# A change to a kernel

A Trainium2 kernel in Tile for eight cores. Each change is traced through the code before it is run; then its result is given, and at the end why.

## The inputs

From the reference program:

~~~python
kernel_name = 'mk_flamingo_gated_d1_seqx_r4_15021d'
~~~

The reference program's inputs, by name, type and shape, before any split over the cores:

~~~text
x: bfloat16 [4, 512, 512]
ctx_2048: bfloat16 [4, 512, 512]
g_xattn: bfloat16 [1]
g_ffn: bfloat16 [1]
L0_ffn_gamma: bfloat16 [512]
L0_ffn_beta: bfloat16 [512]
L0_ffn_mu: bfloat16 [512, 16, 128]
L0_ffn_scale: bfloat16 [1]
L0_ffn_W1: bfloat16 [16, 512, 128]
L0_ffn_b1: bfloat16 [16, 128]
L0_ffn_W2: bfloat16 [16, 128, 512]
L0_ffn_b2: bfloat16 [16, 512]
~~~

## The kernel

This version passes the check below.

~~~python
import concourse.tile as tile
from concourse import mybir
from concourse.libnrt import (
    PhysicalAddress,
    get_dma_mask_from_physical,
    logical_to_physical_core_id,
)
from concourse.masks import make_identity
BF = mybir.dt.bfloat16
F32 = mybir.dt.float32
ALU = mybir.AluOpType
ACT = mybir.ActivationFunctionType
AX = mybir.AxisListType
ENG = mybir.EngineType
MESH = ("core_a", "core_b")
EPS = 1e-5
MAGIC_FLOOR = 24576.0
def input_shard_spec():
    return {
        "x": (MESH, "hbm", None),
        "ctx_2048": (MESH, None, None),
        "L0_ffn_mu": (None, "hbm", None),
        "L0_ffn_W1": ("hbm", None, None),
        "L0_ffn_b1": ("hbm", None),
        "L0_ffn_W2": ("hbm", None, None),
        "L0_ffn_b2": ("hbm", None),
    }
def route(arm, rank):
    chip = arm.logical - arm.logical % 8
    phys = logical_to_physical_core_id(chip + rank, arm.node_id_4)
    pa = PhysicalAddress.from_phys(phys)
    mask = get_dma_mask_from_physical(arm.pa.phys, phys)
    return dict(pid=pa.pnc, routing_id=pa.rid, dma_engine_mask=mask)
def kernel(tc: tile.TileContext, ins: dict, outs: list) -> None:
    nc = tc.nc
    x_d, ctx_d = ins["x"], ins["ctx_2048"]
    mu_d = ins["L0_ffn_mu"]
    out = outs[0]
    V, S, G, T = nc.vector, nc.scalar, nc.gpsimd, nc.tensor
    with (
        tc.sbuf_pool(name="const", bufs=1) as cp,
        tc.sbuf_pool(name="wk", bufs=1) as wp,
        tc.psum_pool(name="ps", bufs=6) as pp,
        tc.psum_pool(name="pt", bufs=2) as ptp,
    ):
        e1s = cp.tile([128, 514], F32, name="e1s")
        e1r = cp.tile([128, 514], F32, name="e1r")
        snd = [cp.tile([128, 258], F32, name=f"snd{t}") for t in range(2)]
        rcv = [cp.tile([128, 258], F32, name=f"rcv{t}") for t in range(2)]
        yout = [cp.tile([128, 512], BF, name="yout0"), cp.tile([128, 256], BF, name="yout1"), cp.tile([128, 256], BF, name="yout2")]
        gat = [cp.tile([128, 8, 512], BF, name="gat0"), cp.tile([128, 8, 256], BF, name="gat1"), cp.tile([128, 8, 256], BF, name="gat2")]
        ctx_sb = wp.tile([128, 4, 512], BF, name="ctx_sb")
        x_sb = cp.tile([128, 2, 512], BF, name="x_sb")
        cv = ctx_d[0].rearrange("(nb p) k -> p nb k", p=128)
        nc.sync.dma_start(out=ctx_sb[:, 0:2], in_=cv[:, 0:2])
        nc.scalar.dma_start(out=x_sb[:], in_=x_d[0].rearrange("(p t) d -> p t d", t=2))
        nc.sync.dma_start(out=ctx_sb[:, 2:4], in_=cv[:, 2:4])
        sc3 = cp.tile([128, 3], BF, name="sc3")
        for i, k in enumerate(("g_xattn", "g_ffn", "L0_ffn_scale")):
            G.dma_start(out=sc3[:, i : i + 1], in_=ins[k][:].partition_broadcast(128))
        gam = cp.tile([128, 512], BF, name="gam")
        bet = cp.tile([128, 512], BF, name="bet")
        nc.sync.dma_start(out=gam[:], in_=ins["L0_ffn_gamma"][:].partition_broadcast(128))
        nc.sync.dma_start(out=bet[:], in_=ins["L0_ffn_beta"][:].partition_broadcast(128))
        b1r = wp.tile([8, 128], BF, name="b1r")
        nc.sync.dma_start(out=b1r[:], in_=ins["L0_ffn_b1"][:])
        mu = cp.tile([128, 4, 1024], BF, name="mu")
        nc.sync.dma_start(out=mu[:], in_=mu_d[:].rearrange("(c p) e s -> p c (e s)", p=128))
        W1 = cp.tile([128, 4, 8, 128], BF, name="W1")
        for c in range(4):
            nc.sync.dma_start(out=W1[:, c], in_=ins["L0_ffn_W1"][:, c * 128 : (c + 1) * 128].rearrange("e p h -> p e h"))
        W2 = cp.tile([128, 8, 512], BF, name="W2")
        nc.sync.dma_start(out=W2[:], in_=ins["L0_ffn_W2"][:].rearrange("e p d -> p e d"))
        b2b = cp.tile([128, 4, 512], BF, name="b2b")
        b2r = cp.tile([1, 4, 512], BF, name="b2r")
        b2v = ins["L0_ffn_b2"][:].rearrange("(e two) d -> two e d", two=2)
        nc.sync.dma_start(out=b2r[:], in_=b2v[1:2])
        nc.sync.dma_start(out=b2b[:], in_=b2v[0].partition_broadcast(128))
        ident = cp.tile([128, 128], BF, name="ident")
        make_identity(nc, ident[:])
        ones = cp.tile([128, 128], BF, name="ones")
        G.memset(ones[:], 1.0)
        identf = cp.tile([128, 128], F32, name="identf")
        G.tensor_copy(identf[:], ident[:])
        nhalf = cp.tile([128, 8], F32, name="nhalf")
        G.memset(nhalf[:], -0.5)
        XW = cp.tile([128, 4, 8, 132], BF, name="XW")
        G.memset(XW[:, :, :, 128:129], 1.0)
        def rsqrt(o, i):
            G.tensor_tensor(o, i, nhalf[:, 0 : i.shape[-1]], ALU.pow)
        th = cp.tile([128, 2], F32, name="th")
        S.activation(th[:], sc3[:, 0:2], ACT.Tanh)
        with tc.collective(
            replica_groups=[list(range(8))],
            shared_outs=[e1r[:], rcv[0][:], rcv[1][:], gat[0][:], gat[1][:], gat[2][:]],
            sems=6,
        ) as cc:
            amw = wp.tile([128, 16], BF, name="amw")
            for g in range(2):
                V.tensor_reduce(amw[:, g * 8 : g * 8 + 8], ctx_sb[:, 2 * g : 2 * g + 2].rearrange("p a (b k) -> p (a b) k", k=128), AX.X, ALU.max, apply_absolute_value=True)
            pa = ptp.tile([16, 128], BF, name="pa", tag="pt")
            T.transpose(pa[:], amw[:], ident[:])
            amc = wp.tile([16, 1], BF, name="amc")
            V.tensor_reduce(amc[:], pa[:], AX.X, ALU.max)
            pb = pp.tile([128, 16], F32, name="pb", tag="ps")
            T.matmul(pb[:], amc[:].to_broadcast([16, 128]), ident[0:16, 0:16], start=True, stop=True)
            st = wp.tile([128, 2, 6], F32, name="st")
            mv = wp.tile([128, 2, 2], F32, name="mv")
            for t in range(2):
                V.bn_stats(st[:, t], x_sb[:, t])
                V.bn_aggr(mv[:, t], st[:, t])
            rs = wp.tile([128, 2], F32, name="rs")
            V.tensor_scalar(rs[:], mv[:, :, 1], EPS, None, ALU.add)
            rsqrt(rs[:], rs[:])
            safw = wp.tile([128, 16], F32, name="safw")
            V.tensor_scalar(safw[:], pb[:], 1e-6, None, ALU.max)
            scw = wp.tile([128, 16], F32, name="scw")
            V.reciprocal(scw[:], safw[:])
            V.tensor_scalar(scw[:], scw[:], 448.0, None, ALU.mult)
            dqw = wp.tile([128, 16], F32, name="dqw")
            V.tensor_scalar(dqw[:], safw[:], th[:, 0:1], 1.0 / 448.0, ALU.mult, ALU.mult)
            qw = wp.tile([128, 4, 512], F32, name="qw")
            pw = wp.tile([128, 4, 512], F32, name="pw")
            rw = wp.tile([128, 4, 512], BF, name="rw")
            def quant_w(nb):
                for kb in range(4):
                    i = nb * 4 + kb
                    S.activation(qw[:, nb, kb * 128 : (kb + 1) * 128], ctx_sb[:, nb, kb * 128 : (kb + 1) * 128], ACT.Copy, scale=scw[:, i : i + 1])
                S.activation(pw[:, nb], qw[:, nb], ACT.Abs, scale=1048576.0)
                V.tensor_scalar(pw[:, nb], pw[:, nb], MAGIC_FLOOR, None, ALU.max)
                V.tensor_tensor(qw[:, nb], pw[:, nb], qw[:, nb], ALU.add)
                G.tensor_tensor(rw[:, nb], pw[:, nb], qw[:, nb], ALU.subtract)
            xc = wp.tile([128, 2, 512], F32, name="xc")
            for t in range(2):
                V.tensor_scalar(xc[:, t], x_sb[:, t], mv[:, t, 0:1], None, ALU.subtract)
            quant_w(0)
            am = wp.tile([128, 8], F32, name="am")
            V.tensor_reduce(am[:], xc[:].rearrange("p a (b k) -> p (a b) k", k=128), AX.X, ALU.max, apply_absolute_value=True)
            saf = wp.tile([128, 8], F32, name="saf")
            scx = wp.tile([128, 8], F32, name="scx")
            dqx = wp.tile([128, 8], F32, name="dqx")
            for t in range(2):
                V.tensor_scalar(saf[:, t * 4 : t * 4 + 4], am[:, t * 4 : t * 4 + 4], rs[:, t : t + 1], 1e-4, ALU.mult, ALU.max)
            V.reciprocal(scx[:], saf[:])
            for t in range(2):
                V.tensor_scalar(scx[:, t * 4 : t * 4 + 4], scx[:, t * 4 : t * 4 + 4], rs[:, t : t + 1], 448.0, ALU.mult, ALU.mult)
            V.tensor_scalar(dqx[:], saf[:], 1.0 / 448.0, None, ALU.mult)
            quant_w(1)
            qx = wp.tile([128, 8, 128], F32, name="qx")
            px = wp.tile([128, 8, 128], F32, name="px")
            wx = wp.tile([128, 8, 128], F32, name="wx")
            rx = wp.tile([128, 8, 128], BF, name="rx")
            xT = wp.tile([128, 4, 256], BF, name="xT")
            xcb = xc[:].rearrange("p a (b k) -> p (a b) k", k=128)
            def quant_x(t):
                sl = slice(t * 4, t * 4 + 4)
                V.tensor_tensor(qx[:, sl], xcb[:, sl], scx[:, sl].unsqueeze(2).to_broadcast([128, 4, 128]), ALU.mult)
                S.activation(px[:, sl], qx[:, sl], ACT.Abs, scale=1048576.0)
                V.scalar_tensor_tensor(wx[:, sl], px[:, sl], MAGIC_FLOOR, qx[:, sl], ALU.max, ALU.add)
                V.scalar_tensor_tensor(rx[:, sl], px[:, sl], MAGIC_FLOOR, wx[:, sl], ALU.max, ALU.subtract)
                for i in range(t * 4, t * 4 + 4):
                    V.tensor_scalar(rx[:, i], rx[:, i], dqx[:, i : i + 1], None, ALU.mult)
                pt = ptp.tile([128, 4, 128], BF, name="ptx", tag="pt")
                for kb in range(4):
                    T.transpose(pt[:, kb], rx[:, t * 4 + kb], ident[:])
                S.activation(xT[:, :, t * 128 : (t + 1) * 128], pt[:], ACT.Copy)
            quant_w(2)
            quant_x(0)
            quant_w(3)
            wT = wp.tile([128, 4, 512], BF, name="wT")
            for kb in range(4):
                pt = ptp.tile([128, 512], BF, name="ptw", tag="pt")
                for nb in range(4):
                    T.transpose(pt[:, nb * 128 : (nb + 1) * 128], rw[:, nb, kb * 128 : (kb + 1) * 128], ident[:])
                V.tensor_tensor(
                    wT[:, kb].rearrange("p (a b) -> p a b", b=128),
                    pt[:].rearrange("p (a b) -> p a b", b=128),
                    dqw[:].rearrange("p (a b) -> p b a", b=4)[:, kb].unsqueeze(2).to_broadcast([128, 4, 128]),
                    ALU.mult,
                )
            x1 = cp.tile([128, 2, 512], F32, name="x1")
            st2 = wp.tile([128, 2, 6], F32, name="st2")
            mv2 = wp.tile([128, 2, 2], F32, name="mv2")
            r2 = wp.tile([128, 2], F32, name="r2")
            ssq = wp.tile([128, 2], F32, name="ssq")
            rn = cp.tile([128, 2], F32, name="rn")
            junk = wp.tile([128, 512], BF, name="junk")
            xg = wp.tile([128, 2, 512], F32, name="xg")
            xl = cp.tile([128, 2, 512], BF, name="xl")
            e1v = e1s[:, 0:512].bitcast(BF).rearrange("p (c n) -> p c n", c=4)
            def tile_ln(t):
                pm = pp.tile([128, 512], F32, name="pm", tag="ps")
                T.matmul(pm[:], ident[:], x_sb[:, t], start=True, stop=False)
                for kb in range(4):
                    T.matmul(pm[:], xT[:, kb, t * 128 : (t + 1) * 128], wT[:, kb], start=False, stop=kb == 3)
                V.bn_stats(st2[:, t], pm[:])
                V.bn_aggr(mv2[:, t], st2[:, t])
                V.tensor_scalar(r2[:, t : t + 1], mv2[:, t, 1:2], 1.0 + EPS, EPS * EPS, ALU.mult, ALU.add)
                rsqrt(r2[:, t : t + 1], r2[:, t : t + 1])
                V.scalar_tensor_tensor(xg[:, t], pm[:], mv2[:, t, 0:1], gam[:], ALU.subtract, ALU.mult)
                S.activation(x1[:, t], pm[:], ACT.Copy)
                V.scalar_tensor_tensor(xl[:, t], xg[:, t], r2[:, t : t + 1], bet[:], ALU.mult, ALU.add)
                S.activation(junk[:], xl[:, t], ACT.Square, accum_out=ssq[:, t : t + 1])
                V.tensor_scalar(rn[:, t : t + 1], ssq[:, t : t + 1], 1e-24, None, ALU.max)
                rsqrt(rn[:, t : t + 1], rn[:, t : t + 1])
                V.tensor_scalar(rn[:, t : t + 1], rn[:, t : t + 1], sc3[:, 2:3], None, ALU.mult)
                pt = ptp.tile([128, 4, 128], BF, name="ptn", tag="pt")
                for c in range(4):
                    T.transpose(pt[:, c], xl[:, t, c * 128 : (c + 1) * 128], ident[:])
                S.activation(e1v[:, :, t * 128 : (t + 1) * 128], pt[:], ACT.Copy)
            tile_ln(0)
            quant_x(1)
            tile_ln(1)
            V.tensor_copy(e1s[:, 512:514], rn[:])
            for arm in tc.SwitchCoreId([ENG.Pool], n=128):
                r = arm.logical % 8
                cc.remote_dma(e1r[:], e1s[:], remote_sem=cc.sems[0], **route(arm, r ^ 1))
            cc.wait_inc(cc.sems[0], 16, acquire=[e1r[:]])
            e1w = e1r[:, 0:512].bitcast(BF).rearrange("p (c n) -> p c n", c=4)
            rnp = e1r[:, 512:514]
            musq = wp.tile([128, 4, 1024], BF, name="musq")
            for c in range(4):
                S.activation(musq[:, c], mu[:, c], ACT.Square)
            pn = pp.tile([128, 8], F32, name="pn", tag="ps")
            for s in range(8):
                for c in range(4):
                    T.matmul(pn[:, s : s + 1], musq[:, c, s * 128 : (s + 1) * 128], ones[:, 0:1], start=c == 0, stop=c == 3)
            rmu = wp.tile([128, 8], F32, name="rmu")
            V.tensor_scalar(rmu[:], pn[:], 1e-24, None, ALU.max)
            rsqrt(rmu[:], rmu[:])
            rmb = wp.tile([128, 1024], F32, name="rmb")
            for g in range(2):
                pr = pp.tile([128, 4, 128], F32, name="pr", tag="ps")
                for j in range(4):
                    T.matmul(pr[:, j], rmu[:, g * 4 + j : g * 4 + j + 1].to_broadcast([128, 128]), identf[:], start=True, stop=True)
                S.activation(rmb[:, g * 512 : (g + 1) * 512], pr[:].rearrange("p a b -> p (a b)"), ACT.Copy)
            for c in range(4):
                for g in range(2):
                    sl = slice(g * 512, (g + 1) * 512)
                    (V if c < 2 else G).tensor_tensor(mu[:, c, sl], mu[:, c, sl], rmb[:, sl], ALU.mult)
            pb1 = ptp.tile([128, 8], BF, name="pb1", tag="pt")
            T.transpose(pb1[:], b1r[:], ident[0:8, 0:8])
            b1 = cp.tile([128, 8], F32, name="b1")
            V.tensor_copy(b1[:], pb1[:])
            EA = cp.tile([128, 4, 1024], BF, name="EA")
            rsum2 = wp.tile([128, 4, 2], F32, name="rsum2")
            rsum = cp.tile([128, 4], F32, name="rsum")
            def lhs(nt, c):
                return (e1v, e1w)[nt // 2][:, c, (nt % 2) * 128 : (nt % 2 + 1) * 128]
            def proj(nt):
                for g in range(2):
                    px_ = pp.tile([128, 4, 128], F32, name="pxw", tag="ps")
                    for c in range(4):
                        T.matmul(px_[:], lhs(nt, c), W1[:, c, g * 4 : g * 4 + 4], start=c == 0, stop=c == 3)
                    nc.any.tensor_copy(XW[:, nt, g * 4 : g * 4 + 4, 0:128], px_[:])
            def logits(nt):
                sc = rn[:, nt : nt + 1] if nt < 2 else rnp[:, nt - 2 : nt - 1]
                for g in range(2):
                    pl = pp.tile([128, 512], F32, name="pl", tag="ps")
                    for c in range(4):
                        T.matmul(pl[:], lhs(nt, c), mu[:, c, g * 512 : (g + 1) * 512], start=c == 0, stop=c == 3)
                    S.activation(EA[:, nt, g * 512 : (g + 1) * 512], pl[:], ACT.Exp, scale=sc, accum_out=rsum2[:, nt, g : g + 1])
            EB = cp.tile([128, 8, 512], BF, name="EB")
            def flip(s):
                pt = ptp.tile([128, 512], BF, name="ptE", tag="pt")
                for nt in range(4):
                    T.transpose(pt[:, nt * 128 : (nt + 1) * 128], EA[:, nt, s * 128 : (s + 1) * 128], ident[:])
                V.tensor_copy(EB[:, s], pt[:])
            proj(0)
            proj(1)
            logits(0)
            logits(1)
            logits(2)
            logits(3)
            gd = wp.tile([128, 1], F32, name="gd")
            S.activation(gd[:], rsum2[:, 3, 1:2], ACT.Gelu)
            proj(2)
            proj(3)
            V.tensor_tensor(rsum[:], rsum2[:, :, 0], rsum2[:, :, 1], ALU.add)
            V.tensor_copy(snd[0][:, 256:258], rsum[:, 2:4])
            hs = wp.tile([128, 8, 128], BF, name="hs")
            rcs = wp.tile([128, 8], F32, name="rcs")
            hT = cp.tile([128, 8, 128], BF, name="hT")
            so = cp.tile([128, 8, 512], BF, name="so")
            def hidden(k):
                ph = pp.tile([128, 2, 130], F32, name="ph", tag="ps")
                for j in range(2):
                    e = 2 * k + j
                    for nt in range(4):
                        T.matmul(ph[:, j, 0:129], EA[:, nt, e * 128 : (e + 1) * 128], XW[:, nt, e, 0:129], start=nt == 0, stop=nt == 3)
                V.reciprocal(rcs[:, 2 * k : 2 * k + 2], ph[:, :, 128])
                pt = ptp.tile([128, 2, 128], BF, name="pth", tag="pt")
                for j in range(2):
                    e = 2 * k + j
                    V.tensor_scalar(hs[:, e], ph[:, j, 0:128], rcs[:, e : e + 1], None, ALU.mult)
                    T.transpose(pt[:, j], hs[:, e], ident[:])
                    S.activation(hT[:, e], pt[:, j], ACT.Gelu, bias=b1[:, e : e + 1])
            def slot_out(e):
                po = pp.tile([128, 512], F32, name="po", tag="ps")
                if e % 2 == 0:
                    T.matmul(po[:], hT[:, e], W2[:, e], start=True, stop=True)
                    V.tensor_tensor(so[:, e], po[:], b2b[:, e // 2], ALU.add)
                else:
                    T.matmul(po[:], ones[0:1, 0:128], b2r[:, e // 2], start=True, stop=False)
                    T.matmul(po[:], hT[:, e], W2[:, e], start=False, stop=True)
                    S.activation(so[:, e], po[:], ACT.Copy)
            for k in range(4):
                hidden(k)
                flip(2 * k)
                flip(2 * k + 1)
            for e in range(8):
                slot_out(e)
            def combine(nt, lo=0, hi=512):
                pc = pp.tile([128, hi - lo], F32, name="pc", tag="ps")
                for s in range(8):
                    T.matmul(pc[:], EB[:, s, nt * 128 : (nt + 1) * 128], so[:, s, lo:hi], start=s == 0, stop=s == 7)
                return pc
            den = wp.tile([128, 2], F32, name="den")
            z = wp.tile([128, 2, 512], F32, name="z")
            for t in range(2):
                pc = combine(2 + t)
                nc.any.tensor_copy(snd[t][:, 0:256].bitcast(BF), pc[:])
                n = 258 if t == 0 else 256
                for arm in tc.SwitchCoreId([ENG.Pool], n=128):
                    r = arm.logical % 8
                    cc.remote_dma(rcv[t][:, 0:n], snd[t][:, 0:n], remote_sem=cc.sems[1 + t], **route(arm, r ^ 1))
            cc.wait_inc(cc.sems[1], 16, acquire=[rcv[0][:]])
            V.tensor_tensor(den[:], rsum[:, 0:2], rcv[0][:, 256:258], ALU.add)
            V.reciprocal(den[:], den[:])
            V.tensor_scalar(den[:], den[:], th[:, 1:2], None, ALU.mult)
            V.scalar_tensor_tensor(z[:, 0], rcv[0][:, 0:256].bitcast(BF), den[:, 0:1], x1[:, 0], ALU.mult, ALU.add)
            pc = combine(0)
            V.scalar_tensor_tensor(yout[0][:], pc[:], den[:, 0:1], z[:, 0], ALU.mult, ALU.add)
            cc.wait_inc(cc.sems[2], 16, acquire=[rcv[1][:]])
            V.scalar_tensor_tensor(z[:, 1], rcv[1][:, 0:256].bitcast(BF), den[:, 1:2], x1[:, 1], ALU.mult, ALU.add)
            for i in range(2):
                pc = combine(1, i * 256, i * 256 + 256)
                V.scalar_tensor_tensor(yout[1 + i][:], pc[:], den[:, 1:2], z[:, 1, i * 256 : i * 256 + 256], ALU.mult, ALU.add)
            o = out[:].rearrange("b n d -> (b n d)").rearrange("(r p t d) -> p r t d", r=8, p=128, t=2)
            parts = [o[:, :, 0, :], o[:, :, 1, 0:256], o[:, :, 1, 256:512]]
            for arm in tc.SwitchCoreId([ENG.Pool, ENG.SP], n=128):
                r = arm.logical % 8
                for i in range(3):
                    if r:
                        cc.remote_dma(gat[i][:, r], yout[i][:], remote_sem=cc.sems[3 + i], **route(arm, 0))
                    else:
                        nc.sync.dma_start(out=parts[i][:, 0], in_=yout[i][:])
                        cc.wait_inc(cc.sems[3 + i], 3 * 16 + 4 * 8, acquire=[gat[i][:]])
                        nc.sync.dma_start(out=parts[i][:, 1:8], in_=gat[i][:, 1:8])
~~~

## The check

Each version is built for the chip and then run in the instruction-level simulator with its race detector on. The run must end, and the outputs must be finite and agree with the reference within bounds. A version can fail by a data race, a semaphore race, a deadlock, NaN or inf, wrong values, a read of memory that it has not written, or a refusal by the build. The simulator fills memory that was never written with NaN and refuses most reads of bytes that still belong to an earlier tile. Tile gives a tile its slot at its first write; tiles of one tag take their slots in the order in which the code first writes them, while other ready work may be reordered; a deadlock over slots is found when the kernel is built.

## Change 1, to the kernel above

~~~diff
--- before.py
+++ after.py
@@ -18,7 +18,7 @@
 def input_shard_spec():
     return {
         "x": (MESH, "hbm", None),
-        "ctx_2048": (MESH, None, None),
+        "ctx_2048": (MESH, "hbm", None),
         "L0_ffn_mu": (None, "hbm", None),
         "L0_ffn_W1": ("hbm", None, None),
         "L0_ffn_b1": ("hbm", None),
@@ -36,36 +36,43 @@
     x_d, ctx_d = ins["x"], ins["ctx_2048"]
     mu_d = ins["L0_ffn_mu"]
     out = outs[0]
+    order = tc.manual_schedule(engines={ENG.PE, ENG.Activation, ENG.DVE, ENG.Pool})
     V, S, G, T = nc.vector, nc.scalar, nc.gpsimd, nc.tensor
     with (
         tc.sbuf_pool(name="const", bufs=1) as cp,
         tc.sbuf_pool(name="wk", bufs=1) as wp,
         tc.psum_pool(name="ps", bufs=6) as pp,
         tc.psum_pool(name="pt", bufs=2) as ptp,
+        order,
     ):
+        wTs = cp.tile([128, 4, 256], BF, name="wTs")
+        wT = cp.tile([128, 2, 4, 256], BF, name="wT")
         e1s = cp.tile([128, 514], F32, name="e1s")
         e1r = cp.tile([128, 514], F32, name="e1r")
         snd = [cp.tile([128, 258], F32, name=f"snd{t}") for t in range(2)]
         rcv = [cp.tile([128, 258], F32, name=f"rcv{t}") for t in range(2)]
         yout = [cp.tile([128, 512], BF, name="yout0"), cp.tile([128, 256], BF, name="yout1"), cp.tile([128, 256], BF, name="yout2")]
         gat = [cp.tile([128, 8, 512], BF, name="gat0"), cp.tile([128, 8, 256], BF, name="gat1"), cp.tile([128, 8, 256], BF, name="gat2")]
-        ctx_sb = wp.tile([128, 4, 512], BF, name="ctx_sb")
+        warm = wp.tile([128, 4], F32, name="warm")
+        V.memset(warm[:], 0.0)
+        ctx_sb = wp.tile([128, 2, 512], BF, name="ctx_sb")
         x_sb = cp.tile([128, 2, 512], BF, name="x_sb")
-        cv = ctx_d[0].rearrange("(nb p) k -> p nb k", p=128)
-        nc.sync.dma_start(out=ctx_sb[:, 0:2], in_=cv[:, 0:2])
+        nc.sync.dma_start(out=ctx_sb[:], in_=ctx_d[0].rearrange("(nb p) k -> p nb k", p=128))
         nc.scalar.dma_start(out=x_sb[:], in_=x_d[0].rearrange("(p t) d -> p t d", t=2))
-        nc.sync.dma_start(out=ctx_sb[:, 2:4], in_=cv[:, 2:4])
+        S.activation(warm[:, 0:1], warm[:, 1:2], ACT.Tanh)
         sc3 = cp.tile([128, 3], BF, name="sc3")
         for i, k in enumerate(("g_xattn", "g_ffn", "L0_ffn_scale")):
             G.dma_start(out=sc3[:, i : i + 1], in_=ins[k][:].partition_broadcast(128))
+        mu = cp.tile([128, 4, 1024], BF, name="mu")
+        muv = mu_d[:].rearrange("(c p) e s -> p c (e s)", p=128)
+        for c in range(2):
+            nc.sync.dma_start(out=mu[:, 2 * c : 2 * c + 2], in_=muv[:, 2 * c : 2 * c + 2])
         gam = cp.tile([128, 512], BF, name="gam")
         bet = cp.tile([128, 512], BF, name="bet")
         nc.sync.dma_start(out=gam[:], in_=ins["L0_ffn_gamma"][:].partition_broadcast(128))
         nc.sync.dma_start(out=bet[:], in_=ins["L0_ffn_beta"][:].partition_broadcast(128))
         b1r = wp.tile([8, 128], BF, name="b1r")
         nc.sync.dma_start(out=b1r[:], in_=ins["L0_ffn_b1"][:])
-        mu = cp.tile([128, 4, 1024], BF, name="mu")
-        nc.sync.dma_start(out=mu[:], in_=mu_d[:].rearrange("(c p) e s -> p c (e s)", p=128))
         W1 = cp.tile([128, 4, 8, 128], BF, name="W1")
         for c in range(4):
             nc.sync.dma_start(out=W1[:, c], in_=ins["L0_ffn_W1"][:, c * 128 : (c + 1) * 128].rearrange("e p h -> p e h"))
@@ -78,106 +85,150 @@
         nc.sync.dma_start(out=b2b[:], in_=b2v[0].partition_broadcast(128))
         ident = cp.tile([128, 128], BF, name="ident")
         make_identity(nc, ident[:])
+        nhalf = cp.tile([128, 8], F32, name="nhalf")
+        G.memset(nhalf[:], -0.5)
         ones = cp.tile([128, 128], BF, name="ones")
         G.memset(ones[:], 1.0)
         identf = cp.tile([128, 128], F32, name="identf")
         G.tensor_copy(identf[:], ident[:])
-        nhalf = cp.tile([128, 8], F32, name="nhalf")
-        G.memset(nhalf[:], -0.5)
         XW = cp.tile([128, 4, 8, 132], BF, name="XW")
         G.memset(XW[:, :, :, 128:129], 1.0)
         def rsqrt(o, i):
             G.tensor_tensor(o, i, nhalf[:, 0 : i.shape[-1]], ALU.pow)
         th = cp.tile([128, 2], F32, name="th")
-        S.activation(th[:], sc3[:, 0:2], ACT.Tanh)
         with tc.collective(
             replica_groups=[list(range(8))],
-            shared_outs=[e1r[:], rcv[0][:], rcv[1][:], gat[0][:], gat[1][:], gat[2][:]],
-            sems=6,
+            shared_outs=[wT[:], e1r[:], rcv[0][:], rcv[1][:], gat[0][:], gat[1][:], gat[2][:]],
+            sems=7,
         ) as cc:
-            amw = wp.tile([128, 16], BF, name="amw")
-            for g in range(2):
-                V.tensor_reduce(amw[:, g * 8 : g * 8 + 8], ctx_sb[:, 2 * g : 2 * g + 2].rearrange("p a (b k) -> p (a b) k", k=128), AX.X, ALU.max, apply_absolute_value=True)
-            pa = ptp.tile([16, 128], BF, name="pa", tag="pt")
+            amw = wp.tile([128, 8], BF, name="amw")
+            V.tensor_reduce(amw[:], ctx_sb[:].rearrange("p a (b k) -> p (a b) k", k=128), AX.X, ALU.max, apply_absolute_value=True)
+            pa = ptp.tile([8, 128], BF, name="pa", tag="pt")
             T.transpose(pa[:], amw[:], ident[:])
-            amc = wp.tile([16, 1], BF, name="amc")
-            V.tensor_reduce(amc[:], pa[:], AX.X, ALU.max)
-            pb = pp.tile([128, 16], F32, name="pb", tag="ps")
-            T.matmul(pb[:], amc[:].to_broadcast([16, 128]), ident[0:16, 0:16], start=True, stop=True)
             st = wp.tile([128, 2, 6], F32, name="st")
             mv = wp.tile([128, 2, 2], F32, name="mv")
-            for t in range(2):
-                V.bn_stats(st[:, t], x_sb[:, t])
-                V.bn_aggr(mv[:, t], st[:, t])
             rs = wp.tile([128, 2], F32, name="rs")
-            V.tensor_scalar(rs[:], mv[:, :, 1], EPS, None, ALU.add)
-            rsqrt(rs[:], rs[:])
-            safw = wp.tile([128, 16], F32, name="safw")
-            V.tensor_scalar(safw[:], pb[:], 1e-6, None, ALU.max)
-            scw = wp.tile([128, 16], F32, name="scw")
-            V.reciprocal(scw[:], safw[:])
-            V.tensor_scalar(scw[:], scw[:], 448.0, None, ALU.mult)
-            dqw = wp.tile([128, 16], F32, name="dqw")
-            V.tensor_scalar(dqw[:], safw[:], th[:, 0:1], 1.0 / 448.0, ALU.mult, ALU.mult)
-            qw = wp.tile([128, 4, 512], F32, name="qw")
-            pw = wp.tile([128, 4, 512], F32, name="pw")
-            rw = wp.tile([128, 4, 512], BF, name="rw")
-            def quant_w(nb):
-                for kb in range(4):
-                    i = nb * 4 + kb
-                    S.activation(qw[:, nb, kb * 128 : (kb + 1) * 128], ctx_sb[:, nb, kb * 128 : (kb + 1) * 128], ACT.Copy, scale=scw[:, i : i + 1])
-                S.activation(pw[:, nb], qw[:, nb], ACT.Abs, scale=1048576.0)
-                V.tensor_scalar(pw[:, nb], pw[:, nb], MAGIC_FLOOR, None, ALU.max)
-                V.tensor_tensor(qw[:, nb], pw[:, nb], qw[:, nb], ALU.add)
-                G.tensor_tensor(rw[:, nb], pw[:, nb], qw[:, nb], ALU.subtract)
             xc = wp.tile([128, 2, 512], F32, name="xc")
-            for t in range(2):
-                V.tensor_scalar(xc[:, t], x_sb[:, t], mv[:, t, 0:1], None, ALU.subtract)
-            quant_w(0)
+            xcb = xc[:].rearrange("p a (b k) -> p (a b) k", k=128)
             am = wp.tile([128, 8], F32, name="am")
-            V.tensor_reduce(am[:], xc[:].rearrange("p a (b k) -> p (a b) k", k=128), AX.X, ALU.max, apply_absolute_value=True)
             saf = wp.tile([128, 8], F32, name="saf")
             scx = wp.tile([128, 8], F32, name="scx")
             dqx = wp.tile([128, 8], F32, name="dqx")
-            for t in range(2):
-                V.tensor_scalar(saf[:, t * 4 : t * 4 + 4], am[:, t * 4 : t * 4 + 4], rs[:, t : t + 1], 1e-4, ALU.mult, ALU.max)
-            V.reciprocal(scx[:], saf[:])
-            for t in range(2):
-                V.tensor_scalar(scx[:, t * 4 : t * 4 + 4], scx[:, t * 4 : t * 4 + 4], rs[:, t : t + 1], 448.0, ALU.mult, ALU.mult)
-            V.tensor_scalar(dqx[:], saf[:], 1.0 / 448.0, None, ALU.mult)
-            quant_w(1)
             qx = wp.tile([128, 8, 128], F32, name="qx")
             px = wp.tile([128, 8, 128], F32, name="px")
             wx = wp.tile([128, 8, 128], F32, name="wx")
             rx = wp.tile([128, 8, 128], BF, name="rx")
+            dgx = wp.tile([128, 8, 128], BF, name="dgx")
             xT = wp.tile([128, 4, 256], BF, name="xT")
-            xcb = xc[:].rearrange("p a (b k) -> p (a b) k", k=128)
-            def quant_x(t):
+            def x_stats(t):
+                V.bn_stats(st[:, t], x_sb[:, t])
+            def x_center(t):
+                V.bn_aggr(mv[:, t], st[:, t])
+                V.tensor_scalar(rs[:, t : t + 1], mv[:, t, 1:2], EPS, None, ALU.add)
+                rsqrt(rs[:, t : t + 1], rs[:, t : t + 1])
+                V.tensor_scalar(xc[:, t], x_sb[:, t], mv[:, t, 0:1], None, ALU.subtract)
+            def x_max(t):
                 sl = slice(t * 4, t * 4 + 4)
-                V.tensor_tensor(qx[:, sl], xcb[:, sl], scx[:, sl].unsqueeze(2).to_broadcast([128, 4, 128]), ALU.mult)
+                V.tensor_reduce(am[:, sl], xcb[:, sl], AX.X, ALU.max, apply_absolute_value=True)
+            def x_scale(t):
+                sl = slice(t * 4, t * 4 + 4)
+                V.tensor_scalar(saf[:, sl], am[:, sl], rs[:, t : t + 1], 1e-4, ALU.mult, ALU.max)
+                V.reciprocal(scx[:, sl], saf[:, sl])
+                V.tensor_scalar(scx[:, sl], scx[:, sl], rs[:, t : t + 1], 448.0, ALU.mult, ALU.mult)
+                V.tensor_scalar(dqx[:, sl], saf[:, sl], 1.0 / 448.0, None, ALU.mult)
+            def x_q(t):
+                sl = slice(t * 4, t * 4 + 4)
+                if t == 0:
+                    V.tensor_tensor(qx[:, sl], xcb[:, sl], scx[:, sl].unsqueeze(2).to_broadcast([128, 4, 128]), ALU.mult)
+                else:
+                    for i in range(4, 8):
+                        S.activation(qx[:, i], xcb[:, i], ACT.Copy, scale=scx[:, i : i + 1])
                 S.activation(px[:, sl], qx[:, sl], ACT.Abs, scale=1048576.0)
+            def x_round(t, eng):
+                sl = slice(t * 4, t * 4 + 4)
                 V.scalar_tensor_tensor(wx[:, sl], px[:, sl], MAGIC_FLOOR, qx[:, sl], ALU.max, ALU.add)
                 V.scalar_tensor_tensor(rx[:, sl], px[:, sl], MAGIC_FLOOR, wx[:, sl], ALU.max, ALU.subtract)
+            def x_diag(t):
                 for i in range(t * 4, t * 4 + 4):
-                    V.tensor_scalar(rx[:, i], rx[:, i], dqx[:, i : i + 1], None, ALU.mult)
-                pt = ptp.tile([128, 4, 128], BF, name="ptx", tag="pt")
+                    G.tensor_scalar(dgx[:, i], ident[:], dqx[:, i : i + 1], None, ALU.mult)
+            def x_flip(t):
+                pt = pp.tile([128, 4, 128], F32, name="ptx", tag="ps")
                 for kb in range(4):
-                    T.transpose(pt[:, kb], rx[:, t * 4 + kb], ident[:])
+                    T.matmul(pt[:, kb], rx[:, t * 4 + kb], dgx[:, t * 4 + kb], start=True, stop=True)
                 S.activation(xT[:, :, t * 128 : (t + 1) * 128], pt[:], ACT.Copy)
-            quant_w(2)
-            quant_x(0)
-            quant_w(3)
-            wT = wp.tile([128, 4, 512], BF, name="wT")
+            x_stats(0)
+            amc = wp.tile([8, 1], BF, name="amc")
+            V.tensor_reduce(amc[:], pa[:], AX.X, ALU.max)
+            pb = pp.tile([128, 8], F32, name="pb", tag="ps")
+            T.matmul(pb[:], amc[:].to_broadcast([8, 128]), ident[0:8, 0:8], start=True, stop=True)
+            x_center(0)
+            safw = wp.tile([128, 8], F32, name="safw")
+            V.tensor_scalar(safw[:], pb[:], 1e-6, None, ALU.max)
+            scw = wp.tile([128, 8], F32, name="scw")
+            V.reciprocal(scw[:], safw[:])
+            V.tensor_scalar(scw[:], scw[:], 448.0, None, ALU.mult)
+            qw = wp.tile([128, 2, 512], F32, name="qw")
+            pw = wp.tile([128, 2, 512], F32, name="pw")
+            ww = wp.tile([128, 2, 512], F32, name="ww")
+            rw = wp.tile([128, 2, 512], BF, name="rw")
             for kb in range(4):
-                pt = ptp.tile([128, 512], BF, name="ptw", tag="pt")
-                for nb in range(4):
-                    T.transpose(pt[:, nb * 128 : (nb + 1) * 128], rw[:, nb, kb * 128 : (kb + 1) * 128], ident[:])
+                sl = slice(kb * 128, (kb + 1) * 128)
+                V.tensor_scalar(qw[:, 0, sl], ctx_sb[:, 0, sl], scw[:, kb : kb + 1], None, ALU.mult)
+            for kb in range(4):
+                sl = slice(kb * 128, (kb + 1) * 128)
+                S.activation(qw[:, 1, sl], ctx_sb[:, 1, sl], ACT.Copy, scale=scw[:, 4 + kb : 5 + kb])
+                if kb == 2:
+                    S.activation(pw[:, 0], qw[:, 0], ACT.Abs, scale=1048576.0)
+            S.activation(pw[:, 1], qw[:, 1], ACT.Abs, scale=1048576.0)
+            x_max(0)
+            V.scalar_tensor_tensor(ww[:, 0], pw[:, 0], MAGIC_FLOOR, qw[:, 0], ALU.max, ALU.add)
+            V.scalar_tensor_tensor(rw[:, 0], pw[:, 0], MAGIC_FLOOR, ww[:, 0], ALU.max, ALU.subtract)
+            V.scalar_tensor_tensor(ww[:, 1], pw[:, 1], MAGIC_FLOOR, qw[:, 1], ALU.max, ALU.add)
+            V.scalar_tensor_tensor(rw[:, 1], pw[:, 1], MAGIC_FLOOR, ww[:, 1], ALU.max, ALU.subtract)
+            S.activation(th[:], sc3[:, 0:2], ACT.Tanh)
+            dqw = wp.tile([128, 8], F32, name="dqw")
+            V.tensor_scalar(dqw[:], safw[:], th[:, 0:1], 1.0 / 448.0, ALU.mult, ALU.mult)
+            x_scale(0)
+            x_diag(0)
+            x_q(0)
+            ptw = [ptp.tile([128, 2, 2, 128], BF, name=f"ptw{g}", tag="pt") for g in range(2)]
+            for nb in range(2):
+                for kb in range(4):
+                    T.transpose(ptw[kb // 2][:, kb % 2, nb], rw[:, nb, kb * 128 : (kb + 1) * 128], ident[:])
+            dqv = dqw[:].rearrange("p (a b) -> p b a", b=4)
+            for g in range(2):
                 V.tensor_tensor(
-                    wT[:, kb].rearrange("p (a b) -> p a b", b=128),
-                    pt[:].rearrange("p (a b) -> p a b", b=128),
-                    dqw[:].rearrange("p (a b) -> p b a", b=4)[:, kb].unsqueeze(2).to_broadcast([128, 4, 128]),
+                    wTs[:, 2 * g : 2 * g + 2].rearrange("p a (b k) -> p a b k", k=128),
+                    ptw[g][:],
+                    dqv[:, 2 * g : 2 * g + 2].unsqueeze(3).to_broadcast([128, 2, 2, 128]),
                     ALU.mult,
                 )
+            for arm in tc.SwitchCoreId([ENG.Pool], n=128):
+                r = arm.logical % 8
+                for to in (r ^ 1, r):
+                    cc.remote_dma(wT[:, r % 2], wTs[:], remote_sem=cc.sems[6], **route(arm, to))
+            x_round(0, V)
+            x_flip(0)
+            musq = wp.tile([128, 4, 1024], BF, name="musq")
+            for c in range(2):
+                S.activation(musq[:, c], mu[:, c], ACT.Square)
+            x_stats(1)
+            x_center(1)
+            x_max(1)
+            x_scale(1)
+            x_diag(1)
+            x_q(1)
+            x_round(1, V)
+            for c in range(2, 4):
+                S.activation(musq[:, c], mu[:, c], ACT.Square)
+            pn = pp.tile([128, 8], F32, name="pn", tag="ps")
+            for s in range(8):
+                for c in range(4):
+                    T.matmul(pn[:, s : s + 1], musq[:, c, s * 128 : (s + 1) * 128], ones[:, 0:1], start=c == 0, stop=c == 3)
+            rmu = wp.tile([128, 8], F32, name="rmu")
+            V.tensor_scalar(rmu[:], pn[:], 1e-24, None, ALU.max)
+            rsqrt(rmu[:], rmu[:])
+            cc.wait_inc(cc.sems[6], 32, acquire=[wT[:]])
             x1 = cp.tile([128, 2, 512], F32, name="x1")
             st2 = wp.tile([128, 2, 6], F32, name="st2")
             mv2 = wp.tile([128, 2, 2], F32, name="mv2")
@@ -188,63 +239,65 @@
             xg = wp.tile([128, 2, 512], F32, name="xg")
             xl = cp.tile([128, 2, 512], BF, name="xl")
             e1v = e1s[:, 0:512].bitcast(BF).rearrange("p (c n) -> p c n", c=4)
-            def tile_ln(t):
+            pms = {}
+            def attend(t):
                 pm = pp.tile([128, 512], F32, name="pm", tag="ps")
+                pms[t] = pm
                 T.matmul(pm[:], ident[:], x_sb[:, t], start=True, stop=False)
                 for kb in range(4):
-                    T.matmul(pm[:], xT[:, kb, t * 128 : (t + 1) * 128], wT[:, kb], start=False, stop=kb == 3)
+                    T.matmul(pm[:], xT[:, kb, t * 128 : (t + 1) * 128], wT[:, :, kb], start=False, stop=kb == 3)
+            def ln_a(t):
+                pm = pms[t]
                 V.bn_stats(st2[:, t], pm[:])
                 V.bn_aggr(mv2[:, t], st2[:, t])
                 V.tensor_scalar(r2[:, t : t + 1], mv2[:, t, 1:2], 1.0 + EPS, EPS * EPS, ALU.mult, ALU.add)
                 rsqrt(r2[:, t : t + 1], r2[:, t : t + 1])
                 V.scalar_tensor_tensor(xg[:, t], pm[:], mv2[:, t, 0:1], gam[:], ALU.subtract, ALU.mult)
                 S.activation(x1[:, t], pm[:], ACT.Copy)
+            def ln_b(t):
                 V.scalar_tensor_tensor(xl[:, t], xg[:, t], r2[:, t : t + 1], bet[:], ALU.mult, ALU.add)
-                S.activation(junk[:], xl[:, t], ACT.Square, accum_out=ssq[:, t : t + 1])
-                V.tensor_scalar(rn[:, t : t + 1], ssq[:, t : t + 1], 1e-24, None, ALU.max)
-                rsqrt(rn[:, t : t + 1], rn[:, t : t + 1])
-                V.tensor_scalar(rn[:, t : t + 1], rn[:, t : t + 1], sc3[:, 2:3], None, ALU.mult)
                 pt = ptp.tile([128, 4, 128], BF, name="ptn", tag="pt")
                 for c in range(4):
                     T.transpose(pt[:, c], xl[:, t, c * 128 : (c + 1) * 128], ident[:])
                 S.activation(e1v[:, :, t * 128 : (t + 1) * 128], pt[:], ACT.Copy)
-            tile_ln(0)
-            quant_x(1)
-            tile_ln(1)
-            V.tensor_copy(e1s[:, 512:514], rn[:])
-            for arm in tc.SwitchCoreId([ENG.Pool], n=128):
-                r = arm.logical % 8
-                cc.remote_dma(e1r[:], e1s[:], remote_sem=cc.sems[0], **route(arm, r ^ 1))
-            cc.wait_inc(cc.sems[0], 16, acquire=[e1r[:]])
-            e1w = e1r[:, 0:512].bitcast(BF).rearrange("p (c n) -> p c n", c=4)
-            rnp = e1r[:, 512:514]
-            musq = wp.tile([128, 4, 1024], BF, name="musq")
-            for c in range(4):
-                S.activation(musq[:, c], mu[:, c], ACT.Square)
-            pn = pp.tile([128, 8], F32, name="pn", tag="ps")
-            for s in range(8):
-                for c in range(4):
-                    T.matmul(pn[:, s : s + 1], musq[:, c, s * 128 : (s + 1) * 128], ones[:, 0:1], start=c == 0, stop=c == 3)
-            rmu = wp.tile([128, 8], F32, name="rmu")
-            V.tensor_scalar(rmu[:], pn[:], 1e-24, None, ALU.max)
-            rsqrt(rmu[:], rmu[:])
+                S.activation(junk[:], xl[:, t], ACT.Square, accum_out=ssq[:, t : t + 1])
+            def ln_c(t):
+                V.tensor_scalar(rn[:, t : t + 1], ssq[:, t : t + 1], 1e-24, None, ALU.max)
+                rsqrt(rn[:, t : t + 1], rn[:, t : t + 1])
+                V.tensor_scalar(rn[:, t : t + 1], rn[:, t : t + 1], sc3[:, 2:3], None, ALU.mult)
             rmb = wp.tile([128, 1024], F32, name="rmb")
-            for g in range(2):
+            def mu_row(g):
                 pr = pp.tile([128, 4, 128], F32, name="pr", tag="ps")
                 for j in range(4):
                     T.matmul(pr[:, j], rmu[:, g * 4 + j : g * 4 + j + 1].to_broadcast([128, 128]), identf[:], start=True, stop=True)
                 S.activation(rmb[:, g * 512 : (g + 1) * 512], pr[:].rearrange("p a b -> p (a b)"), ACT.Copy)
-            for c in range(4):
-                for g in range(2):
-                    sl = slice(g * 512, (g + 1) * 512)
-                    (V if c < 2 else G).tensor_tensor(mu[:, c, sl], mu[:, c, sl], rmb[:, sl], ALU.mult)
+            def mu_scale(eng, c, g):
+                sl = slice(g * 512, (g + 1) * 512)
+                eng.tensor_tensor(mu[:, c, sl], mu[:, c, sl], rmb[:, sl], ALU.mult)
+            attend(0)
+            mu_row(0)
+            ln_a(0)
+            mu_scale(G, 2, 0)
+            mu_row(1)
+            x_flip(1)
+            ln_b(0)
+            attend(1)
+            mu_scale(V, 0, 0)
+            mu_scale(V, 1, 0)
+            ln_c(0)
+            mu_scale(G, 3, 0)
+            ln_a(1)
+            mu_scale(G, 2, 1)
+            mu_scale(V, 0, 1)
+            mu_scale(V, 1, 1)
             pb1 = ptp.tile([128, 8], BF, name="pb1", tag="pt")
             T.transpose(pb1[:], b1r[:], ident[0:8, 0:8])
             b1 = cp.tile([128, 8], F32, name="b1")
-            V.tensor_copy(b1[:], pb1[:])
             EA = cp.tile([128, 4, 1024], BF, name="EA")
             rsum2 = wp.tile([128, 4, 2], F32, name="rsum2")
             rsum = cp.tile([128, 4], F32, name="rsum")
+            e1w = e1r[:, 0:512].bitcast(BF).rearrange("p (c n) -> p c n", c=4)
+            rnp = e1r[:, 512:514]
             def lhs(nt, c):
                 return (e1v, e1w)[nt // 2][:, c, (nt % 2) * 128 : (nt % 2 + 1) * 128]
             def proj(nt):
@@ -252,7 +305,11 @@
                     px_ = pp.tile([128, 4, 128], F32, name="pxw", tag="ps")
                     for c in range(4):
                         T.matmul(px_[:], lhs(nt, c), W1[:, c, g * 4 : g * 4 + 4], start=c == 0, stop=c == 3)
-                    nc.any.tensor_copy(XW[:, nt, g * 4 : g * 4 + 4, 0:128], px_[:])
+                    o_ = XW[:, nt, g * 4 : g * 4 + 4, 0:128]
+                    if g == 0 or nt < 2:
+                        S.activation(o_, px_[:], ACT.Copy)
+                    else:
+                        V.tensor_copy(o_, px_[:])
             def logits(nt):
                 sc = rn[:, nt : nt + 1] if nt < 2 else rnp[:, nt - 2 : nt - 1]
                 for g in range(2):
@@ -267,13 +324,21 @@
                     T.transpose(pt[:, nt * 128 : (nt + 1) * 128], EA[:, nt, s * 128 : (s + 1) * 128], ident[:])
                 V.tensor_copy(EB[:, s], pt[:])
             proj(0)
+            ln_b(1)
+            ln_c(1)
+            V.tensor_copy(e1s[:, 512:514], rn[:])
+            for arm in tc.SwitchCoreId([ENG.Pool], n=128):
+                r = arm.logical % 8
+                cc.remote_dma(e1r[:], e1s[:], remote_sem=cc.sems[0], **route(arm, r ^ 1))
+            mu_scale(V, 3, 1)
+            V.tensor_copy(b1[:], pb1[:])
+            logits(0)
             proj(1)
-            logits(0)
             logits(1)
+            cc.wait_inc(cc.sems[0], 16, acquire=[e1r[:]])
             logits(2)
             logits(3)
-            gd = wp.tile([128, 1], F32, name="gd")
-            S.activation(gd[:], rsum2[:, 3, 1:2], ACT.Gelu)
+            S.activation(warm[:, 2:3], warm[:, 1:2], ACT.Gelu)
             proj(2)
             proj(3)
             V.tensor_tensor(rsum[:], rsum2[:, :, 0], rsum2[:, :, 1], ALU.add)
@@ -282,17 +347,20 @@
             rcs = wp.tile([128, 8], F32, name="rcs")
             hT = cp.tile([128, 8, 128], BF, name="hT")
             so = cp.tile([128, 8, 512], BF, name="so")
-            def hidden(k):
+            def hid_a(k):
                 ph = pp.tile([128, 2, 130], F32, name="ph", tag="ps")
                 for j in range(2):
                     e = 2 * k + j
                     for nt in range(4):
                         T.matmul(ph[:, j, 0:129], EA[:, nt, e * 128 : (e + 1) * 128], XW[:, nt, e, 0:129], start=nt == 0, stop=nt == 3)
                 V.reciprocal(rcs[:, 2 * k : 2 * k + 2], ph[:, :, 128])
+                for j in range(2):
+                    e = 2 * k + j
+                    V.tensor_scalar(hs[:, e], ph[:, j, 0:128], rcs[:, e : e + 1], None, ALU.mult)
+            def hid_b(k):
                 pt = ptp.tile([128, 2, 128], BF, name="pth", tag="pt")
                 for j in range(2):
                     e = 2 * k + j
-                    V.tensor_scalar(hs[:, e], ph[:, j, 0:128], rcs[:, e : e + 1], None, ALU.mult)
                     T.transpose(pt[:, j], hs[:, e], ident[:])
                     S.activation(hT[:, e], pt[:, j], ACT.Gelu, bias=b1[:, e : e + 1])
             def slot_out(e):
@@ -304,12 +372,30 @@
                     T.matmul(po[:], ones[0:1, 0:128], b2r[:, e // 2], start=True, stop=False)
                     T.matmul(po[:], hT[:, e], W2[:, e], start=False, stop=True)
                     S.activation(so[:, e], po[:], ACT.Copy)
-            for k in range(4):
-                hidden(k)
-                flip(2 * k)
-                flip(2 * k + 1)
-            for e in range(8):
-                slot_out(e)
+            hid_a(0)
+            hid_a(1)
+            flip(0)
+            flip(1)
+            hid_b(0)
+            hid_a(2)
+            flip(2)
+            hid_b(1)
+            hid_a(3)
+            flip(3)
+            slot_out(0)
+            hid_b(2)
+            slot_out(1)
+            flip(4)
+            slot_out(2)
+            hid_b(3)
+            slot_out(3)
+            flip(5)
+            slot_out(4)
+            slot_out(5)
+            flip(6)
+            slot_out(6)
+            slot_out(7)
+            flip(7)
             def combine(nt, lo=0, hi=512):
                 pc = pp.tile([128, hi - lo], F32, name="pc", tag="ps")
                 for s in range(8):
@@ -319,7 +405,7 @@
             z = wp.tile([128, 2, 512], F32, name="z")
             for t in range(2):
                 pc = combine(2 + t)
-                nc.any.tensor_copy(snd[t][:, 0:256].bitcast(BF), pc[:])
+                S.activation(snd[t][:, 0:256].bitcast(BF), pc[:], ACT.Copy)
                 n = 258 if t == 0 else 256
                 for arm in tc.SwitchCoreId([ENG.Pool], n=128):
                     r = arm.logical % 8
~~~

### Trace

1. Hunks in the order of the diff.
   - Spec: `ctx_2048` becomes `(MESH, "hbm", None)`, so each core holds half the rows.
   - Setup: `tc.manual_schedule` covers PE, Activation, DVE and Pool. New tiles are `wTs` [128,4,256], `wT` [128,2,4,256] and `warm`. `ctx_sb` shrinks to [128,2,512], and `mu` loads in two halves.
   - Collective: `wT` joins `shared_outs`, and `sems=7`.
   - Quantisation: the weight side has 8 blocks instead of 16. The x side is split into `x_*` helpers, and the x transpose becomes a matmul with `dgx` into a `ps` tile. `wTs` is sent twice on `cc.sems[6]`, with a wait for 32.
   - LayerNorm: split into `attend`, `ln_a`, `ln_b`, `ln_c`, with `mu_row` and `mu_scale` interleaved. The `sems[0]` wait moves after `logits(1)`.
   - Tail: `hidden` becomes `hid_a`/`hid_b`, flips and slot outputs interleave, and `nc.any` copies become `S`/`V`.

2. Sharding and layout. Does half of ctx land in the right columns? `x` is split the same way by `"hbm"`, and the output view `(r p t d)` puts rank r's 256 rows at r, so the hbm index is r % 2. The local rows are nb*128+p with nb 0..1. Sender r writes `wT[:, r % 2]`, and `wT[:, :, kb]` reads as h*256 + nb*128 + p, which is the full row order of 512. The 128×128 quantisation blocks do not straddle a shard.

3. Weight scale indices. `amw` column is nb*4+kb. `qw[:, 0]` uses `scw[:, kb]`, and `qw[:, 1]` uses `scw[:, 4 + kb]`. `ptw[kb // 2][:, kb % 2, nb]` is scaled by `dqv[:, 2g:2g+2]`, which has shape [128,2 (kb),2 (nb)] from strides 1 and 4. For kb=3, nb=1 that is column 7, as needed. The operands have three free dimensions, [2,2,128]; the Trainium skill gives tensor_tensor three 3-D patterns, while partitions come from dim 0 alone, so the three later dims fit if the 3-D count is of free dims.

4. Signs and rounding. `ww = max(p, M) + q` and `rw = max(p, M) - ww` give minus the rounded q. `rx` is negated likewise, so the product stays positive. The old code was negated on both sides as well. The in-place update of `qw` is gone, and `ww` is its own tile, fully written before each read.

5. x transpose by matmul. `T.matmul(pt[:, kb], rx[:, i], dgx[:, i])` yields out[k, p] = rx[p, k]·dqx[p], the scaled transpose. `dgx` rounds dqx to bf16, a relative error of about 2^-9, the same order as the former bf16 rounding of the scaled `rx`. Four single start/stop matmuls share one bank. Each start clears bits only, and no group accumulates afterwards, so earlier columns keep their data. `ptx` is 4*128*4 = 2048 bytes, one bank. `G.tensor_scalar` touches only SBUF, legal for Pool.

6. Exchange on `sems[6]`. Each core runs `for to in (r ^ 1, r)`. Core 0 writes slot 0 on cores 1 and 0, and core 1 writes slot 1 on cores 0 and 1. Each core therefore receives two transfers. Does each add 16? The pair route already adds 16 on `sems[0]`. The gather constant `3 * 16 + 4 * 8` gives 16 for ranks 1 to 3 and 8 for four others. A self route is nearer than any of these, so 16 is consistent, although the mask function is not printed. The sum is 32, reachable only when both are complete, so neither transfer can stand in for the other. Index 6 is inside `sems=7`.

7. Can the exchange hang across cores? Both sends precede `cc.wait_inc(cc.sems[6], 32, ...)` in program order, and their data come only from `wTs`, hence from local ctx and `th`. No core needs its partner's data before sending. `wTs` is written once, so nothing overwrites it during a send. `wT` has no local engine access before the wait, and `attend(0)` comes after it. The same holds for `sems[0]`: the send is before `logits(0)`, the wait is before `logits(2)`, and the first use of `e1w`/`rnp` follows.

8. `pt` slots (2) under fixed order. `pa`, `ptw0`, `ptw1`: the third needs `pa` released, and its reader `amc` comes earlier. Then `ptn0` and `pb1`, followed by `ptn1`. `pb1` is read only after `ln_b(1)` by `V.tensor_copy(b1[:], pb1[:])`. Does `ptn1` need `pb1`'s slot? It can take the slot of `ptn0`, whose reader is the e1v copy in `ln_b(0)`. The tail sequence is E0, E1, h0, E2, h1, E3, h2, E4, h3, E5, E6, E7. Every tile's readers are issued within its own helper, so no reuse waits on a later line.

9. `ps` slots (6). The order is pb, ptx0, pn, pm0, pr0, pr1, ptx1, pm1, then two `pxw` from `proj(0)`. The seventh, ptx1, needs `pb`, read by `safw`. The eighth needs ptx0, read by the xT copy; the ninth needs pn, read by `rmu`; the tenth can take the slot of pr0, read by the `rmb` copy in `mu_row(0)`. All are earlier lines, so the slots form no cycle.

10. Engine-order cycles. ACT runs pw1, then `th`, then px0; DVE waits for `th` in `dqw` after `rw` and at that point needs nothing later from ACT. `x_q(1)` on ACT waits for `scx` from DVE, which waits for Pool's `rsqrt`. Pool has only the `wTs` send in front of it, which DVE feeds earlier. `pn` waits for musq 2..3, which follow px1 on ACT. Each dependency points backwards in the text, so program order per engine suffices.

11. Coverage of moved reads. The `mu_scale` calls are (2,0), (0,0), (1,0), (3,0), (2,1), (0,1), (1,1), (3,1): all eight, and all before `logits(0)`; `musq` reads `mu` before them. `e1s` receives both halves of e1v and `rn` before its send. `warm` is memset whole before both warm-up activations. `snd[0][:, 256:258]` is written before the combine send, and t=1 sends only 256 columns.

12. Tail. `slot_out(2)` and `slot_out(3)` follow `hid_b(1)`, 4 and 5 follow `hid_b(2)`, and 6 and 7 follow `hid_b(3)`. `flip(7)` precedes `combine(2)`, so `EB` and `so` are complete.

13. Matmul shape in `attend`: `pm[:]` is [128,512] while `wT[:, :, kb]` is [128,2,256]. Both hold 512 elements per partition, and `pm` lies in one bank, within the 512-column limit. A builder demand for identical rank is not printed, so a small risk remains. SBUF shrinks: `qw`, `pw`, `rw` and `ctx_sb` lose 12 KiB in total, against 8 KiB for `ww`, `dgx` and `wTs`.

14. No step leads to a failure. The riskiest new access is the partner's and the core's own write into `wT`, closed by `cc.wait_inc(cc.sems[6], 32, acquire=[wT[:]])` ahead of `attend(0)`. The residual doubts are the self route's increment and the mixed-rank matmul. A pass is forecast.

Verdict before the run: it passes the check (chance of passing: 77 in 100).

### Result

The version passed the check.

## Why change 1 passed

A near version read memory that it had not written, or went out of bounds:

~~~text
concourse.bass_interp.WorkerFailure: Worker process crashed during simulation: 1 (exit code 1), 2 (exit code 1), 3 (exit code 1), 4 (exit code 1), 5 (exit code 1), 6 (exit code 1), 7 (exit code 1), 8 (exit code 1)
Worker 1 raised RuntimeError: Attempt to read data for sbuf tensor qw_202 (id: 56) accessed memory that's partially uninitialized
(The other workers' errors are in this exception's `raised`, and on stderr.)
~~~

From that version to this one:

~~~diff
--- before.py
+++ after.py
@@ -175,4 +175,6 @@
                 sl = slice(kb * 128, (kb + 1) * 128)
                 V.tensor_scalar(qw[:, 0, sl], ctx_sb[:, 0, sl], scw[:, kb : kb + 1], None, ALU.mult)
+            for kb in range(4):
+                sl = slice(kb * 128, (kb + 1) * 128)
                 S.activation(qw[:, 1, sl], ctx_sb[:, 1, sl], ACT.Copy, scale=scw[:, 4 + kb : 5 + kb])
                 if kb == 2:
~~~

The place most easily broken is the early `S.activation(pw[:, 0], qw[:, 0], ACT.Abs, scale=1048576.0)`, which sits inside a loop at `kb == 2` yet reads all four 128-column blocks of `qw[:, 0]`.

In the passing version a first loop runs `V.tensor_scalar(qw[:, 0, sl], ...)` for kb 0 to 3, covering columns 0 to 511. Only then does the second loop, headed by its own `for kb in range(4):`, issue the ACT writes of `qw[:, 1, sl]` and, on its third trip, the Abs.

The near version lacks that second header, so both writes share one loop. At kb = 2 only columns 0 to 383 of `qw[:, 0]` have been written in program order; columns 384 to 511 are written on the next trip. Tile orders a read after the writes the code has already traced, so it cannot wait for a later write. The message names `qw_202` as "partially uninitialized", which fits exactly one unwritten quarter; the instruction itself is not named, but every other read of `qw` comes after the loop that fills it, so this Abs is the only read that can raise it.

The rule comes from the check (unwritten memory may as a rule not be read) and the code's order.

On a chip. No chip run of this version is shown, and a pass in the simulator leaves that open.

The trace in hindsight. The forecast was right, but the trace never tested the line nearest to failure: the Abs under `if kb == 2`. Step 4 checked `ww` ("fully written before each read") and step 3 the scale indices; neither counted the blocks of `qw[:, 0]` written before that Abs.

Step 13's SBUF sum holds. Per partition `qw` and `pw` lose 4096 bytes each, `rw` and `ctx_sb` 2048 each, 12288 in all; `ww`, `dgx` and `wTs` add 4096 + 2048 + 2048, which is 8192, and `wT` stays at 4096 as before.

Step 10 is inexact where it says "Pool has only the `wTs` send in front of it": the four multiplies of `x_diag(0)` also stand on Pool before the `rsqrt` of `x_center(1)`. They are fed by `x_scale(0)`, an earlier line, so the conclusion that there is no cycle stands.

Steps 6 and 13 left the self route and mixed rank open; the pass settles both in the simulator.

To carry over. When an instruction that reads a whole row is placed inside a loop under an index test, count which slices of that row earlier lines have written by that trip.
